# A change to a kernel

A Trainium2 kernel in raw Bass. Each change is traced through the code before it is run; then its result is given, and at the end why.

## The inputs

From the reference program:

~~~python
kernel_name = 'mk_perceiver_d2_seqx_r4_09e98b'
~~~

The reference program's inputs, by name, type and shape:

~~~text
x: float32 [8, 64, 256]
ctx_1024: float32 [8, 1024, 256]
fside_Bx16xSxS2_0: float32 [8, 16, 64, 1024]
L0_xattn_Wq: float32 [256, 256]
L0_xattn_Wk: float32 [256, 256]
L0_xattn_Wv: float32 [256, 256]
L0_xattn_Wo: float32 [256, 256]
L0_xattn_W1: float32 [1024, 256]
L0_xattn_b1: float32 [1024]
L0_xattn_W2: float32 [256, 1024]
L0_xattn_b2: float32 [256]
L0_xattn_g1: float32 [256]
L0_xattn_be1: float32 [256]
L0_xattn_g2: float32 [256]
L0_xattn_be2: float32 [256]
L0_attn_Ww: float32 [256, 256]
L0_attn_Wr: float32 [256, 256]
L0_attn_decay: float32 [4]
L0_attn_log_alpha: float32 [4]
L0_ffn_Wg: float32 [8, 256, 1024]
L0_ffn_Wu: float32 [8, 256, 1024]
L0_ffn_Wd: float32 [8, 1024, 256]
L1_xattn_Wq: float32 [256, 1024]
L1_xattn_Wkv: float32 [256, 2048]
L1_xattn_Wout: float32 [1024, 256]
L1_xattn_bout: float32 [256]
L1_attn_W_qkv: float32 [768, 256]
L1_attn_W_proj: float32 [256, 256]
L1_attn_b_proj: float32 [256]
L1_attn_ln_gamma: float32 [256]
L1_attn_ln_beta: float32 [256]
L1_attn_spatial_centers: float32 [256, 2]
L1_ffn_Wr: float32 [8, 256]
L1_ffn_br: float32 [8]
L1_ffn_W1: float32 [8, 1024, 256]
L1_ffn_b1: float32 [8, 1024]
L1_ffn_W2: float32 [8, 256, 1024]
L1_ffn_b2: float32 [8, 256]
~~~

## The kernel

This version passes the check below. Parts that the changes do not touch are left out, as marked.

~~~python
import numpy as np
import concourse.bass as bass
from concourse import mybir
from concourse.alu_op_type import AluOpType as ALU
F32 = mybir.dt.float32
F32R = mybir.dt.float32r
ACT = mybir.ActivationFunctionType
AX = mybir.AxisListType
P = 128
B, S, D = 8, 64, 256
TOK = B * S
NT = TOK // P
KC = D // P
KEYS = 1024
KT = KEYS // P
H, DK = 16, 16
FF, FC = 1024, 8
NEXP = 8
MH, MD = 4, 64
LEVELS = 6
XH, XD = 16, 64
GRP, GI = 8, 8
GM = KEYS // S
EPS = 1e-5
BIG = 1e30
def const_layout():
    p = np.arange(P)[:, None]
    c = np.arange(P)[None, :]
    c8 = np.arange(8)[None, :]
    i, j = c, p
    same = (i // S) == (j // S)
    parts = {
# ... lines 33 to 36 left out
        "half2": ((p % 32) // DK == np.arange(2)[None, :]),
        "group": np.where(p % GI == c % GI, 0.0, -BIG),
        "upper": same & (i > j),
        "dist": np.where(same & (i > j), i - j, 0),
        "low0": same & (p % 2 == 1) & (c == p - 1),
        "first": np.broadcast_to(8.0 - c8, (P, 8)),
        "rowsel": np.concatenate([np.broadcast_to(p == e, (P, P)) for e in range(NEXP)], 1),
    }
    for k in range(LEVELS):
        s = 2 ** k
        parts[f"up{k}"] = (i // (2 * s) == j // (2 * s)) & (i // s % 2 == 1) & (j // s % 2 == 0)
    at, where, cols = 0, {}, []
    for name, a in parts.items():
# ... lines 50 to 54 left out
CONST_AT, CONST = const_layout()
NVEC = 8
V_B2, V_G2, V_BE2, V_BOUT, V_BPROJ, V_LNG, V_LNB, V_RBR = range(NVEC)
TILES = [("V", n) for n in range(4)] + [("T", u, g) for u in range(6) for g in range(2)]
TILES += [("K", n) for n in range(4)] + [("T", u, g) for u in (6, 7) for g in range(2)]
def tile_bank(*tile):
    return 4 + TILES.index(tile) % 3
class Chain:
    def __init__(self, eng, sem):
        self.eng, self.sem, self.base, self.n = eng, sem, 0, 0
    def add(self, ins):
        self.n += 1
        return ins.then_inc(self.sem, 1)
    def sync(self):
        self.eng.wait_ge(self.sem, self.base + self.n)
    def step(self, ins):
        self.add(ins)
        self.sync()
    def enter(self, i, per):
        self.before, self.per = self.base + self.n, per
        self.base, self.n = i * per + self.before, 0
    def leave(self, times):
        assert self.n == self.per, self.n
        self.base, self.n = self.before + times * self.per, 0
def perceiver(nc, A, out):
    sems = {}
    def sem(name):
        if name not in sems:
            sems[name] = nc.alloc_semaphore(name)
        return sems[name]
    def sb(name, *shape):
        return nc.alloc_sbuf_tensor(name, [P, *shape], F32)
    consts = sb("consts", CONST.shape[1])
    x_tok = sb("x_tok", NT, D)
    xn_tok = sb("xn_tok", NT, D)
    y_tok = sb("y_tok", NT, D)
    tmp_tok = sb("tmp_tok", NT, D)
    xnT = sb("xnT", KC, TOK)
# ... lines 93 to 96 left out
    hT = sb("hT", FC, TOK)
    xnT_h = nc.alloc_sbuf_tensor("xnT_h", [P, KC, TOK], F32R)
    xnT_l = nc.alloc_sbuf_tensor("xnT_l", [P, KC, TOK], F32R)
    arena_base = nc.sbuf_base
    arena = sb("arena", 36000)
    PS = nc.alloc_psum_tensor("PS", [P, 8, 512], F32)
    def C(name):
        a, b = CONST_AT[name]
        return consts[:, a:b]
    class Carve:
        def __init__(self, at=0):
            self.at = at
        def __call__(self, *shape):
            n = int(np.prod(shape))
            v = arena[:, self.at:self.at + n]
            self.at += n
            assert self.at <= 36000, self.at
            if len(shape) == 1:
                return v
            names = "abcd"[:len(shape)]
            return v.rearrange(f"p ({' '.join(names)}) -> p {' '.join(names)}",
                               **{k: s for k, s in zip(names[1:], shape[1:])})
    def carve_r(carve, name, *shape):
        t = nc.alloc_sbuf_tensor_at(name, [P, *shape], F32R, offset=arena_base + 4 * carve.at)
        carve.at += int(np.prod(shape))
        assert carve.at <= 36000, carve.at
        return t
    def wide(ap):
        return ap.bitcast(F32)
    def bank(n, k=1):
        return PS[:, n:n + k, :].rearrange("p a b -> p (a b)")
    def bcast(ap, axis, shape):
        return ap.unsqueeze(axis).to_broadcast([ap.shape[0], *shape])
    def settle(eng, name):
        eng.sem_inc(sem(f"waited_{name}"), 1)
    stats = small[:, 0:24].rearrange("p (t s) -> p t s", t=NT)
    mv = small[:, 24:32].rearrange("p (t s) -> p t s", t=NT)
    var_eps, std, rstd = small[:, 32:36], small[:, 36:40], small[:, 40:44]
    zero8 = small[:, 64:64 + P]
# ... lines 136 to 142 left out
    ca.at = after_w
# ... lines 144 to 159 left out
    MT, IT, T, TT, CT, X = (cb(MH, NT, P) for _ in range(6))
# ... lines 161 to 164 left out
    CW = 6 * P
# ... lines 166 to 172 left out
    U = cd(KC, XH, TOK)
# ... lines 174 to 183 left out
    ve = ce(NT, D)
    Ze = ce(NT, H, S)
    Pz = ce(NT, H, P)
    PzT = ce(2, H, P)
    mxe, rse, rie = ce(NT, H), ce(NT, H), ce(NT, H)
    cf = Carve()
    wf1 = [cf(KC, FF) for _ in range(2)]
    wf2 = [cf(FC, D) for _ in range(2)]
    bf1 = [cf(FC) for _ in range(2)]
    wrt, b2f = cf(KC, NEXP), cf(D)
    rel = cf(2, TOK)
    logit, eq8, oh8 = cf(NT, NEXP), cf(NT, NEXP), cf(NT, NEXP)
    top = cf(NT)
    ohT = cf(TOK)
    chosen = cf(NEXP, TOK)
    def ln_dve(dve, ch, k, src, dst):
        for t in range(NT):
            ch.add(dve.bn_stats(stats[:, t, :], src[:, t, :]))
        ch.sync()
        for t in range(NT):
            ch.add(dve.bn_aggr(mv[:, t, :], stats[:, t, :]))
        ch.sync()
        dve.tensor_scalar_add(var_eps, mv[:, :, 1], EPS).then_inc(sem("ln_var"), 1)
        dve.wait_ge(sem("ln_std"), k)
        ch.step(dve.reciprocal(rstd, std))
        for t in range(NT):
            last = dve.tensor_scalar(dst[:, t, :], src[:, t, :], mv[:, t, 0:1], rstd[:, t:t + 1],
                                     ALU.subtract, ALU.mult)
            if t < NT - 1:
                ch.add(last)
        return last
    def ln_act(act, k):
        act.wait_ge(sem("ln_var"), k)
        act.activation(std, var_eps, ACT.Sqrt).then_inc(sem("ln_std"), 1)
    def tr_pe(pe, k, src, b0=0):
        pe.wait_ge(sem("tr_src"), k)
        for kc in range(KC):
            for t in range(NT):
                last = pe.transpose(PS[:, b0 + kc, t * P:(t + 1) * P],
                                    src[:, t, kc * P:(kc + 1) * P], C("ident"))
            last.then_inc(sem("tr_ps"), 1)
    def tr_dve(dve, k, dst, b0=0, affine=None):
        dve.wait_ge(sem("tr_ps"), 2 * k - 1)
        if affine:
            dve.tensor_scalar(dst[:, 0], bank(b0), cols[:, 0:1], cols[:, 2:3], ALU.mult,
                              ALU.add).then_inc(sem("tr_sb"), 1)
        else:
            dve.tensor_copy(dst[:, 0], bank(b0)).then_inc(sem("tr_sb"), 1)
    def tr_act(act, k, dst, b0=0, affine=None):
        act.wait_ge(sem("tr_ps"), 2 * k)
        if affine:
            act.activation(dst[:, 1], bank(b0 + 1), ACT.Identity, scale=cols[:, 1:2],
                           bias=cols[:, 3:4]).then_inc(sem("tr_sb"), 1)
        else:
            act.copy(dst[:, 1], bank(b0 + 1)).then_inc(sem("tr_sb"), 1)
    def split_act(act, k, b0=0):
        act.wait_ge(sem("tr_ps"), 2 * k)
        for kc in range(KC):
            act.copy(xnT_h[:, kc], bank(b0 + kc)).then_inc(sem("tr_h"), 1)
    def split_dve(dve, n, b0=0):
        for kc in range(KC):
            dve.wait_ge(sem("tr_h"), 2 * n + kc - 1)
            dve.tensor_tensor(xnT_l[:, kc], bank(b0 + kc), wide(xnT_h[:, kc]), ALU.subtract)\
               .then_inc(sem("tr_l"), 1)
    def mm3(pe, out, a, b, start=True, stop=True):
        pe.matmul(out, a[0], b[0], start=start, stop=False)
        pe.matmul(out, a[0], b[1], start=False, stop=False)
        return pe.matmul(out, a[1], b[0], start=False, stop=stop)
    def tok_mm(pe, lhsT, rhs, b0, s, n=D):
        kk = lhsT.shape[1]
        for t in range(NT):
            for k in range(kk):
                last = pe.matmul(PS[:, b0 + t // 2, (t % 2) * D:(t % 2) * D + n],
                                 lhsT[:, k, t * P:(t + 1) * P], rhs[:, k, 0:n],
                                 start=k == 0, stop=k == kk - 1)
            if t % 2:
                last.then_inc(s, 1)
    def two(ap, i):
        return ap[:, 2 * i:2 * i + 2, :].rearrange("p a b -> p (a b)")
    def vec(i):
        return bcast(vecs[:, i, :], 1, (2, D))
    def pair(ap, i):
        return ap[:, 2 * i:2 * i + 2, :]
    def bankpair(b):
        return PS[:, b, :].rearrange("p (a b) -> p a b", a=2)
    with nc.Block() as block:
        @block.sync
        def _(sp):
            sp.dma_start(x_tok[:], A["x"].rearrange("(t p) d -> p t d", p=P)).then_inc(sem("in_x"), 16)
            sp.dma_start(consts[:], A["consts"]).then_inc(sem("in_const"), 16)
            def w_in(dst, src, s):
                sp.dma_start(dst, src.rearrange("(k p) n -> p k n", p=P)).then_inc(sem(s), 16)
# ... lines 276 to 297 left out
            with sp.Fori(0, NEXP // 2) as i:
                for e2 in range(2):
                    sp.wait_ge(sem("c_wl"), i * 16 + 8 * e2 + 8)
                    settle(sp, "sp")
                    sp.dma_start(stage[e2], A["wall"][bass.ds(i * 2 + e2, 1)].rearrange("a p c n -> p (a c) n"))\
                      .then_inc(sem(f"c_w{e2}"), 16)
            sp.wait_ge(sem("x_tok"), 3)
            w_in(wq1, A["wq1"], "in_wq1")
            w_in(wkT1, A["wkT1"], "in_wk1")
            w_in(wv1, A["wv1"], "in_wvo1")
            w_in(wo1, A["wo1"], "in_wvo1")
            with sp.Fori(0, B) as b:
# ... lines 310 to 315 left out
                sp.dma_start(ctxG, A["ctxG"][bass.ds(b, 1)].rearrange("a p g n -> p (a g) n"))\
                  .then_inc(sem("d_ctxG"), 16)
            sp.wait_ge(sem("x_tok"), 4)
            w_in(wqkv, A["wqkv"], "in_wqkv")
            w_in(wproj, A["wproj"], "in_wproj")
            sp.wait_ge(sem("x_tok"), 5)
            w_in(wrt, A["wrt"], "in_wrt")
            sp.dma_start(b2f[0:NEXP], A["b2f"]).then_inc(sem("in_wrt"), 16)
            with sp.Fori(0, NEXP // 2) as i:
                for e2 in range(2):
                    sp.wait_ge(sem(f"f_wfree{e2}"), i + 1)
                    settle(sp, "sp")
                    e = bass.ds(i * 2 + e2, 1)
                    for dst, src in ((wf1, "w1f"), (wf2, "w2f")):
                        sp.dma_start(dst[e2], A[src][e].rearrange("a (k p) n -> p (a k) n", p=P))\
                          .then_inc(sem(f"f_w{e2}"), 16)
                    sp.dma_start(bf1[e2], A["b1f"][e].rearrange("a p n -> (a p) n"))\
                      .then_inc(sem(f"f_w{e2}"), 16)
            sp.wait_ge(sem("x_tok"), 6)
            sp.dma_start(out.rearrange("(t p) d -> p t d", p=P), x_tok[:]).then_inc(sem("stored"), 16)
            sp.wait_ge(sem("stored"), 16)
        @block.tensor
        def _(pe):
            pe.sem_inc(sem("a_tps"), 16)
            for e2 in range(2):
                pe.sem_inc(sem(f"f_wfree{e2}"), 1)
            pe.sem_inc(sem("d_sim"), 1)
            pe.sem_inc(sem("d_w"), 1)
            pe.sem_inc(sem("c_dn"), 4)
            pe.sem_inc(sem("f_dn"), 4)
            pe.wait_ge(sem("in_const"), 16)
            tr_pe(pe, 1, xn_tok)
            pe.wait_ge(sem("in_wq0"), 16)
            pe.wait_ge(sem("tr_sb"), 2)
            for mo in range(KC):
                for ki in range(KC):
                    last = pe.matmul(bank(2 + mo), wq0[:, ki, mo * P:(mo + 1) * P], xnT[:, ki],
                                     start=ki == 0, stop=ki == KC - 1)
                last.then_inc(sem("a_qps"), 1)
            def tile_free(b, *tile, keys=True):
                at = TILES.index(tile)
                back = 3
                while not keys and TILES[at - back][0] == "K":
                    back += 3
                old, ob = TILES[at - back], b if at >= back else b - 1
                if old[0] == "V":
                    pe.wait_ge(sem("a_vev"), ob * 4 + old[1] + 1)
                elif old[0] == "K":
                    pe.wait_ge(sem("a_kl"), (ob + 1) * 4 + old[1] + 1)
                else:
                    pe.wait_ge(sem(f"a_tev{old[2]}"), ob * 8 + old[1] + 3)
            def keys(b, free=lambda n: None):
                pe.wait_ge(sem("a_cl"), b * 2 + 3)
                for n in range(4):
                    free(n)
                    for ki in range(KC):
                        w, c = slice((n // 2) * P, (n // 2 + 1) * P), slice((n % 2) * 512, (n % 2 + 1) * 512)
                        last = mm3(pe, bank(tile_bank("K", n)), (wk_h[:, ki, w], wk_l[:, ki, w]),
                                   (ctx_h[:, ki, c], ctx_l[:, ki, c]), ki == 0, ki == KC - 1)
                    last.then_inc(sem("a_kps"), 1)
            def weighted(b, kc):
                for g in range(2):
                    pe.wait_ge(sem(f"a_tev{g}"), b * 8 + 4 * kc + 6)
                pe.wait_ge(sem("a_ot"), b * 2 + kc + 1)
                for kt in range(KT):
                    for j in range(4):
# ... lines 382 to 390 left out
                def scores(u):
                    if u % 4 == 0:
                        pe.wait_ge(sem("a_kl"), b * 4 + (2 if u < 4 else 4))
                        pe.wait_ge(sem("a_qz"), b * 4 + (2 if u < 4 else 4))
                    pe.wait_ge(sem("a_z"), b * 8 + u + 1)
                    kc, j = u // 4, u % 4
                    q = [t[:, kc, 2 * j:2 * j + 2, :].rearrange("p a b -> p (a b)") for t in (qz_h, qz_l)]
                    for half in range(2):
                        c = slice(half * 512, (half + 1) * 512)
                        last = mm3(pe, bank(2 * (u % 2) + half), q, (kT_h[:, kc, c], kT_l[:, kc, c]))
                    last.then_inc(sem("a_s"), 1)
                def transposes(u):
                    pe.wait_ge(sem("a_exp"), b * 8 + u + 1)
                    for g in range(2):
                        tile_free(b, "T", u, g, keys=not last_batch)
                        n = tile_bank("T", u, g)
                        for c in range(4):
                            last = pe.transpose(PS[:, n, c * P:(c + 1) * P],
                                                ring[:, u, (4 * g + c) * P:(4 * g + c + 1) * P], C("ident"))
                        last.then_inc(sem("a_tps"), 1)
# ... lines 411 to 435 left out
            def first_free(n):
                if n == 3:
                    pe.wait_ge(sem("a_kl"), 1)
# ... lines 439 to 517 left out
                def down(s):
                    pe.wait_ge(sem("c_hl"), i * 16 + s + 1)
                    for t in range(NT):
                        tk = slice(t * P, (t + 1) * P)
                        last = mm3(pe, PS[:, 4 + t, 0:D], (h_h[:, s % 4, tk], h_l[:, s % 4, tk]),
                                   (w_h[:, s % 4, 4 * P:], w_l[:, s % 4, 4 * P:]), False, False)
                    last.then_inc(sem("c_dn"), 1)
# ... lines 525 to 545 left out
            def q_mm(c):
                if c >= 2:
                    pe.wait_ge(sem("d_qa"), c - 1)
                    pe.wait_ge(sem("d_qd"), c - 1)
                for ki in range(KC):
                    last = pe.matmul(bank(c % 2), wq1[:, ki, c * P:(c + 1) * P], xnT[:, ki],
                                     start=ki == 0, stop=ki == KC - 1)
                last.then_inc(sem("d_q"), 1)
# ... lines 554 to 645 left out
            pe.wait_ge(sem("in_wrt"), 32)
            for t in range(NT):
                for ki in range(KC):
                    last = pe.matmul(PS[:, 2, t * NEXP:(t + 1) * NEXP], xnT[:, ki, t * P:(t + 1) * P],
                                     wrt[:, ki, :], start=ki == 0, stop=ki == KC - 1)
            last.then_inc(sem("f_log"), 1)
            pe.wait_ge(sem("f_oh"), 1)
            for t in range(NT):
                last = pe.transpose(PS[0:NEXP, 3, t * P:(t + 1) * P], oh8[:, t, :], C("ident"))
            last.then_inc(sem("f_oht"), 1)
            pe.wait_ge(sem("f_ohs"), 1)
            for e in range(NEXP):
                if e >= 2:
                    pe.wait_ge(sem("f_ch"), e - 1)
                a, _ = CONST_AT["rowsel"]
                pe.matmul(bank(e % 2), consts[0:NEXP, a + e * P:a + (e + 1) * P], ohT[0:NEXP],
                          start=True, stop=True).then_inc(sem("f_sel"), 1)
            pe.wait_ge(sem("f_ch"), NEXP)
            for t in range(NT):
                pe.matmul(PS[:, 4 + t, 0:D], ohT[0:NEXP, t * P:(t + 1) * P], b2f[0:NEXP],
                          start=True, stop=False)
            with pe.Fori(0, NEXP // 2) as i:
                def down(s):
                    pe.wait_ge(sem("f_hd"), i * 16 + s + 5)
                    for t in range(NT):
                        last = pe.matmul(PS[:, 4 + t, 0:D], hT[:, s % 4, t * P:(t + 1) * P],
                                         wf2[s // 8][:, s % 8, :], start=False, stop=False)
                    last.then_inc(sem("f_dn"), 1)
                    if s % 8 == 7:
                        pe.drain().then_inc(sem(f"f_wfree{s // 8}"), 1)
                for s in range(16):
                    e2, c = s // 8, s % 8
                    if c == 0:
                        pe.wait_ge(sem(f"f_w{e2}"), i * 48 + 48)
                    pe.wait_ge(sem("f_hd"), i * 16 + s + 1)
                    for ki in range(KC):
                        last = pe.matmul(bank(s % 4), wf1[e2][:, ki, c * P:(c + 1) * P], xnT[:, ki],
                                         start=ki == 0, stop=ki == KC - 1)
                    last.then_inc(sem("f_up"), 1)
                    if s >= 2:
                        down(s - 2)
                down(14)
                down(15)
            for t in range(NT):
                last = pe.matmul(PS[:, 4 + t, 0:D], zero8[0:NEXP], b2f[0:NEXP], start=False, stop=True)
            last.then_inc(sem("f_done"), 1)
        @block.scalar
        def _(act):
            act.sem_inc(sem("a_tev1"), 2)
            ln_act(act, 1)
            tr_act(act, 1, xnT)
# ... lines 697 to 699 left out
            for mo in range(KC):
                act.wait_ge(sem("a_qsb"), mo + 1)
                act.copy(q_h[:, mo], qT0[:, mo]).then_inc(sem("a_qh"), 1)
            act.wait_ge(sem("in_wkv0"), 32)
            act.copy(wk_h[:], wk0).then_inc(sem("a_wkvh"), 1)
            act.copy(wv_h[:], wv0).then_inc(sem("a_wkvh"), 1)
            def context(b, ki):
                act.wait_ge(sem("a_ctx_in"), b * 16 + 16)
                act.copy(ctx_h[:, ki], ctxT0[:, ki]).then_inc(sem("a_ch"), 1)
            def keys(b):
                for n in range(4):
                    act.wait_ge(sem("a_kps"), b * 4 + n + 1)
                    act.copy(kT_h[:, n // 2, (n % 2) * 512:(n % 2 + 1) * 512], bank(tile_bank("K", n)))\
                       .then_inc(sem("a_kh"), 1)
            def batch(b, last_batch=False):
                def exps(u):
                    act.wait_ge(sem("a_z"), b * 8 + u + 3)
                    act.activation(ring[:, u, :], ring[:, u, :], ACT.Exp, bias=nmax0[:, u:u + 1], scale=-1.0,
                                   accum_out=rsum0[:, u:u + 1]).then_inc(sem("a_exp"), 1)
                def evac(u):
                    act.wait_ge(sem("a_tps"), b * 16 + 2 * u + 18)
                    act.copy(pT[:, u % 4, 4:8, :].rearrange("p a b -> p (a b)"), bank(tile_bank("T", u, 1)))\
                       .then_inc(sem("a_tev1"), 1)
# ... lines 723 to 782 left out
            def weights(i, s):
                if s % 8 == 0:
                    act.wait_ge(sem(f"c_w{s // 8 % 2}"), (i + s // 16) * 16 + 16)
                act.wait_ge(sem("c_dn"), i * 16 + s + 1)
                act.copy(w_h[:, s % 4, :], stage[s // 8 % 2][:, s % 8, :]).then_inc(sem("c_wh"), 1)
            def experts(i, last_two=False):
                for s in range(16):
                    act.wait_ge(sem("c_g"), i * 16 + s + 1)
                    act.activation(sg[:, s % 2, :], bank(s % 2), ACT.Silu).then_inc(sem("c_sg"), 1)
                    if not (last_two and s >= 14):
                        weights(i, s + 2)
                    act.wait_ge(sem("c_hd"), i * 16 + s + 3)
                    act.wait_ge(sem("c_dn"), i * 16 + s + 1)
                    act.copy(h_h[:, s % 4, :], hm[:, s % 2, :]).then_inc(sem("c_hh"), 1)
# ... lines 797 to 804 left out
            for c in range(FC):
# ... lines 806 to 812 left out
                for h2 in range(2):
                    act.wait_ge(sem("d_u1"), 2 * c + h2 + 1)
                    act.copy(U[:, 1, 2 * c + h2, :], bank(3 + 2 * h2)).then_inc(sem("d_ue1"), 1)
            with act.Fori(0, B) as b:
                for hf in range(2):
                    act.wait_ge(sem("d_z"), b * 2 + hf + 1)
                    act.activation(Z[:, hf], Z[:, hf], ACT.Exp).then_inc(sem("d_e"), 1)
                for hf in range(2):
                    act.wait_ge(sem("d_t"), b * 2 + hf + 1)
                    act.copy(PTx[:, hf].rearrange("p a b -> p (a b)"), bank(2 + hf)).then_inc(sem("d_te"), 1)
                for hf in range(2):
                    act.wait_ge(sem("d_w"), b * 4 + hf * 2 + 3)
# ... lines 825 to 827 left out
            for c in range(FC):
                act.wait_ge(sem("d_o"), c + 1)
                act.copy(hT[:, c, :], bank(c % 2)).then_inc(sem("d_oe"), 1)
            ln_act(act, 7)
            tr_act(act, 8, xnT)
# ... lines 833 to 835 left out
            for i in range(2):
                act.wait_ge(sem("e_v"), i + 1)
                act.copy(two(ve, i), bank(6 + i)).then_inc(sem("e_qsb"), 1)
            for n in range(2 * NT):
                act.wait_ge(sem("e_z"), n + 1)
# ... lines 841 to 844 left out
                act.copy(PzT[:, n // 4 % 2, 4 * (n % 4):4 * (n % 4) + 4, :].rearrange("p a b -> p (a b)"),
                         bank(n % 4)).then_inc(sem("e_te"), 1)
            tr_act(act, 9, aT)
            ln_act(act, 8)
            ln_act(act, 9)
            tr_act(act, 10, xnT)
            act.wait_ge(sem("f_oht"), 1)
            act.copy(ohT[0:NEXP], PS[0:NEXP, 3, :]).then_inc(sem("f_ohs"), 1)
            for e in range(NEXP):
                act.wait_ge(sem("f_sel"), e + 1)
                act.copy(chosen[:, e, :], bank(e % 2)).then_inc(sem("f_ch"), 1)
            with act.Fori(0, NEXP // 2) as i:
                for s in range(16):
                    if s % 8 == 0:
                        act.wait_ge(sem(f"f_w{s // 8}"), i * 48 + 48)
                    act.wait_ge(sem("f_up"), i * 16 + s + 1)
                    act.wait_ge(sem("f_hd"), i * 16 + s + 3)
                    act.activation(rel[:, s % 2, :], bank(s % 4), ACT.Relu, bias=bf1[s // 8][:, s % 8:s % 8 + 1])\
                       .then_inc(sem("f_rel"), 1)
        @block.vector
        def _(dve):
            ch = Chain(dve, sem("dve_own"))
            dve.sem_inc(sem("a_z"), 2)
            dve.sem_inc(sem("a_tev0"), 2)
            dve.sem_inc(sem("a_ot"), 1)
            dve.sem_inc(sem("c_hd"), 2)
            dve.sem_inc(sem("a_cl"), 1)
            dve.sem_inc(sem("c_wl"), 16)
            dve.sem_inc(sem("f_hd"), 4)
            dve.memset(zero8, 0.0).then_inc(sem("c_zero"), 1)
            dve.wait_ge(sem("in_x"), 16)
            ln_dve(dve, ch, 1, x_tok, xn_tok).then_inc(sem("tr_src"), 1)
            tr_dve(dve, 1, xnT)
            def context(b, ki):
                dve.wait_ge(sem("a_ch"), b * 2 + ki + 1)
                dve.tensor_tensor(ctx_l[:, ki], ctxT0[:, ki], wide(ctx_h[:, ki]), ALU.subtract)\
                   .then_inc(sem("a_cl"), 1)
            def keys(b, also=lambda n: None):
                for n in range(4):
                    c = slice((n % 2) * 512, (n % 2 + 1) * 512)
                    dve.wait_ge(sem("a_kh"), b * 4 + n + 1)
                    dve.tensor_tensor(kT_l[:, n // 2, c], bank(tile_bank("K", n)), wide(kT_h[:, n // 2, c]),
                                      ALU.subtract).then_inc(sem("a_kl"), 1)
                    also(n)
            def queries(b, n):
                part, z = ((q_h, qz_h), (q_l, qz_l))[n % 2]
                dve.tensor_tensor(z[:, n // 2], bcast(wide(part[:, n // 2, bass.ds(b * S, S)]), 1, (8, S)),
                                  bcast(C("head8"), 2, (8, S)), ALU.mult).then_inc(sem("a_qz"), 1)
            def inverse(b, kc):
                dve.wait_ge(sem("a_exp"), b * 8 + 4 * kc + 4)
                ch.step(dve.reciprocal(rinv0, rsum0[:, 4 * kc:4 * kc + 4]))
                dve.tensor_tensor(rdiag, bcast(rinv0, 2, (4, 32)), bcast(C("pair32"), 1, (4, 32)),
                                  ALU.mult).then_inc(sem("a_rl"), 1)
            def outputs(b, kc):
                dve.wait_ge(sem("a_pv"), b * 2 + kc + 1)
                ch.step(dve.tensor_scalar(osel, PS[:, 7, 0:S], C("half2")[:, 0:1], None, ALU.mult))
                ch.step(dve.scalar_tensor_tensor(osel2, PS[:, 7, S:2 * S], C("half2")[:, 1:2], osel,
                                                 ALU.mult, ALU.add))
                dve.tensor_tensor(aT[:, kc, bass.ds(b * S, S)], osel2, PS[:, 7, P:P + S], ALU.mult)\
                   .then_inc(sem("a_ot"), 1)
            def batch(b, first=False, last_batch=False):
                def scores(u):
                    dve.wait_ge(sem("a_s"), b * 8 + u + 1)
                    dve.wait_ge(sem(f"a_bias_in{u}"), b * 16 + 16)
                    if not last_batch:
                        settle(dve, "dve")
                    dve.tensor_tensor_reduce(out=ring[:, u, :], in0=bank(2 * (u % 2), 2), in1=ring[:, u, :],
                                             scale=-1.0, scalar=3e38, op0=ALU.add, op1=ALU.min,
                                             accum_out=nmax0[:, u:u + 1]).then_inc(sem("a_z"), 1)
                def evac(u):
                    dve.wait_ge(sem("a_tps"), b * 16 + 2 * u + 17)
                    dve.tensor_copy(pT[:, u % 4, 0:4, :].rearrange("p a b -> p (a b)"), bank(tile_bank("T", u, 0)))\
                       .then_inc(sem("a_tev0"), 1)
# ... lines 918 to 975 left out
            dve.tensor_tensor(x_tok[:], x_tok[:], y_tok[:], ALU.add).then_inc(sem("x_tok"), 1)
            dve.wait_ge(sem("x_tok"), 1)
# ... lines 978 to 1010 left out
                ch.add(dve.tensor_tensor(T[:, h], tiles(C("ident")), T[:, h], ALU.subtract))
                ch.step(dve.tensor_tensor(TT[:, h], MT[:, h], tiles(C("up0")), ALU.mult))
                ch.step(dve.tensor_tensor(TT[:, h], tiles(C("ident")), TT[:, h], ALU.subtract))
# ... lines 1014 to 1041 left out
            dve.sem_inc(sem("x_tok"), 1)
            ln_dve(dve, ch, 5, x_tok, xn_tok).then_inc(sem("tr_src"), 1)
            def weights(i, s):
                dve.wait_ge(sem("c_wh"), i * 16 + s + 1)
                dve.tensor_tensor(w_l[:, s % 4, :], stage[s // 8 % 2][:, s % 8, :], wide(w_h[:, s % 4, :]),
                                  ALU.subtract).then_inc(sem("c_wl"), 1)
            def experts(i, last_two=False):
                for s in range(16):
                    dve.wait_ge(sem("c_sg"), i * 16 + s + 1)
                    dve.wait_ge(sem("c_u"), i * 16 + s + 1)
                    dve.tensor_tensor(hm[:, s % 2, :], bank(2 + s % 2), sg[:, s % 2, :], ALU.mult)\
                       .then_inc(sem("c_hd"), 1)
                    if not (last_two and s >= 14):
                        weights(i, s + 2)
                    dve.wait_ge(sem("c_hh"), i * 16 + s + 1)
                    dve.tensor_tensor(h_l[:, s % 4, :], hm[:, s % 2, :], wide(h_h[:, s % 4, :]), ALU.subtract)\
                       .then_inc(sem("c_hl"), 1)
# ... lines 1059 to 1068 left out
            dve.sem_inc(sem("x_tok"), 1)
# ... lines 1070 to 1118 left out
            dve.sem_inc(sem("x_tok"), 1)
# ... lines 1120 to 1159 left out
            dve.sem_inc(sem("x_tok"), 1)
            ln_dve(dve, ch, 9, x_tok, xn_tok).then_inc(sem("tr_src"), 1)
            tr_dve(dve, 10, xnT)
            dve.wait_ge(sem("f_log"), 1)
            router_b = bcast(vecs[:, V_RBR, 0:NEXP], 1, (NT, NEXP))
            ch.step(dve.tensor_tensor(logit, PS[:, 2, 0:NT * NEXP].rearrange("p (t e) -> p t e", t=NT), router_b,
                                      ALU.add))
            ch.step(dve.reduce_max(top, logit, axis=AX.X))
            ch.step(dve.tensor_tensor(eq8, logit, bcast(top, 2, (NT, NEXP)), ALU.is_equal))
            ch.step(dve.tensor_tensor(eq8, eq8, bcast(C("first"), 1, (NT, NEXP)), ALU.mult))
            ch.step(dve.reduce_max(top, eq8, axis=AX.X))
            dve.tensor_tensor(oh8, eq8, bcast(top, 2, (NT, NEXP)), ALU.is_equal).then_inc(sem("f_oh"), 1)
            dve.wait_ge(sem("f_ch"), NEXP)
            with dve.Fori(0, NEXP // 2) as i:
                for s in range(16):
                    dve.wait_ge(sem("f_rel"), i * 16 + s + 1)
                    dve.wait_ge(sem("f_dn"), i * 16 + s + 1)
                    dve.tensor_tensor(hT[:, s % 4, :], rel[:, s % 2, :],
                                      chosen[:, bass.ds(i * 2 + s // 8, 1), :].rearrange("p a n -> p (a n)"), ALU.mult)\
                       .then_inc(sem("f_hd"), 1)
            dve.wait_ge(sem("f_done"), 1)
            for t in range(NT):
                ch.add(dve.tensor_tensor(x_tok[:, t, :], PS[:, 4 + t, 0:D], x_tok[:, t, :], ALU.add))
            ch.sync()
            dve.sem_inc(sem("x_tok"), 1)
def kernel(**inputs):
    import concourse.bacc as bacc
    from concourse.bass_utils import run_bass_kernel_spmd as run
    a = {k: np.asarray(v) for k, v in inputs.items()}
    t = lambda k: np.ascontiguousarray(a[k].T)
    ctx = a["ctx_1024"]
    cols = np.concatenate([
        a["L0_xattn_g1"].reshape(KC, P).T, a["L0_xattn_be1"].reshape(KC, P).T,
        a["L0_xattn_b1"].reshape(FC, P).T,
        np.broadcast_to(a["L0_attn_decay"], (P, MH)), np.broadcast_to(a["L0_attn_log_alpha"], (P, MH))], 1)
    vecs = np.zeros((NVEC, D), np.float32)
    for i, k in enumerate(["L0_xattn_b2", "L0_xattn_g2", "L0_xattn_be2", "L1_xattn_bout", "L1_attn_b_proj",
                           "L1_attn_ln_gamma", "L1_attn_ln_beta"]):
        vecs[i] = a[k]
    vecs[V_RBR, :NEXP] = a["L1_ffn_br"]
    arrays = {
        "x": a["x"].reshape(TOK, D), "bias": a["fside_Bx16xSxS2_0"], "consts": CONST,
        "ctxT": ctx.transpose(0, 2, 1),
        "ctxG": ctx.reshape(B, GM, GRP, GI, D).transpose(0, 1, 3, 2, 4).reshape(B, P, GRP, D),
        "wq0": t("L0_xattn_Wq"), "wk0": t("L0_xattn_Wk"), "wv0": t("L0_xattn_Wv"), "wo0": t("L0_xattn_Wo"),
        "w1_0": t("L0_xattn_W1"), "w2_0": t("L0_xattn_W2"), "ww": t("L0_attn_Ww"), "wr": t("L0_attn_Wr"),
        "wall": np.concatenate(
            [a[k].reshape(NEXP, KC, P, FC, P).transpose(0, 2, 3, 1, 4).reshape(NEXP, P, FC, KC * P)
             for k in ("L0_ffn_Wg", "L0_ffn_Wu")]
            + [a["L0_ffn_Wd"].reshape(NEXP, FC, P, D).transpose(0, 2, 1, 3)], 3),
        "wq1": a["L1_xattn_Wq"], "wkT1": a["L1_xattn_Wkv"][:, :XH * XD].T, "wv1": a["L1_xattn_Wkv"][:, XH * XD:],
        "wo1": a["L1_xattn_Wout"], "wqkv": t("L1_attn_W_qkv"), "wproj": t("L1_attn_W_proj"),
        "wrt": t("L1_ffn_Wr"), "b2f": a["L1_ffn_b2"],
        "w1f": a["L1_ffn_W1"].transpose(0, 2, 1), "w2f": a["L1_ffn_W2"].transpose(0, 2, 1),
        "b1f": a["L1_ffn_b1"].reshape(NEXP, FC, P).transpose(0, 2, 1),
        "cols": cols, "vecs": vecs,
    }
    nc = bacc.Bacc("TRN2", target_bir_lowering=False, num_devices=1)
    A, sent = {}, {}
    for k, v in arrays.items():
        v = np.ascontiguousarray(v)
        sent[f"in_{k}"] = v
        A[k] = nc.dram_tensor(f"in_{k}", v.shape, mybir.dt.from_np(v.dtype), kind="ExternalInput").ap()
    out = nc.dram_tensor("out", (TOK, D), F32, kind="ExternalOutput").ap()
    perceiver(nc, A, out)
    r = run(nc, [sent], core_ids=[0])
    return r.results[0]["out"].reshape(B, S, D)
~~~

## The check

Each version is built for the chip and then run in the instruction-level simulator with its race detector on. The run must end, and the outputs must be finite and agree with the reference within bounds. A version can fail by a data race, a semaphore race, a deadlock, NaN or inf, wrong values, a read of memory that it has not written, or a refusal by the build. The simulator fills memory that was never written with NaN and refuses most reads of bytes that still belong to an earlier tile. The race detector takes semaphore waits and drains, with what follows from them, as order. Queue order serves between TensorE's matmuls and transposes, except in the row-tile case below; on another engine it does not order a compute instruction's write after an earlier compute instruction's read, whatever the distance. It also counts as data races, when nothing orders them, two engines on one PSUM bank and 32-partition quadrant, reads included; two matmuls from different row tiles of one tiling mode into one bank and quadrant; and two Pool instructions in which different Q7 cores both read or both write the same 16 partitions, the cores being counted from each operand's start partition. A wait on an engine's compute instruction covers its earlier compute instructions. Most reads of SBUF or PSUM bytes last written under another tensor's name are refused, padding included.

## Change 1, to the kernel above

~~~diff
--- before.py
+++ after.py
@@ -16,6 +16,8 @@
 H, DK = 16, 16
 FF, FC = 1024, 8
 NEXP = 8
+NB = NT + NEXP - 1
+ROW1 = KC * FF + FC * D + FC
 MH, MD = 4, 64
 LEVELS = 6
 XH, XD = 16, 64
@@ -40,7 +42,15 @@
         "dist": np.where(same & (i > j), i - j, 0),
         "low0": same & (p % 2 == 1) & (c == p - 1),
         "first": np.broadcast_to(8.0 - c8, (P, 8)),
-        "rowsel": np.concatenate([np.broadcast_to(p == e, (P, P)) for e in range(NEXP)], 1),
+        "ones": np.ones((P, P)),
+        "earlier": (p < c),
+        "column": np.broadcast_to(c, (P, P)),
+        "row": p,
+        "full": np.broadcast_to(P * np.arange(NT), (P, NT)),
+        "before": np.broadcast_to((P * (c8.T > c8)).reshape(1, -1), (P, NEXP * NEXP)),
+        "upto": np.broadcast_to((P * (c8.T >= c8)).reshape(1, -1), (P, NEXP * NEXP)),
+        "block": np.broadcast_to(P * np.arange(NB), (P, NB)),
+        "slot": p + P * np.arange(NB),
     }
     for k in range(LEVELS):
         s = 2 ** k
@@ -117,6 +127,7 @@
             return v.rearrange(f"p ({' '.join(names)}) -> p {' '.join(names)}",
                                **{k: s for k, s in zip(names[1:], shape[1:])})
     def carve_r(carve, name, *shape):
+        carve.at += -(arena_base // 4 + carve.at) % 8
         t = nc.alloc_sbuf_tensor_at(name, [P, *shape], F32R, offset=arena_base + 4 * carve.at)
         carve.at += int(np.prod(shape))
         assert carve.at <= 36000, carve.at
@@ -187,15 +198,29 @@
     PzT = ce(2, H, P)
     mxe, rse, rie = ce(NT, H), ce(NT, H), ce(NT, H)
     cf = Carve()
-    wf1 = [cf(KC, FF) for _ in range(2)]
-    wf2 = [cf(FC, D) for _ in range(2)]
-    bf1 = [cf(FC) for _ in range(2)]
+    wblk = cf(3, ROW1)
+    wf1 = [wblk[:, j, 0:KC * FF].rearrange("p (k n) -> p k n", k=KC) for j in range(3)]
+    wf2 = [wblk[:, j, KC * FF:KC * FF + FC * D].rearrange("p (k n) -> p k n", k=FC) for j in range(3)]
+    bf1 = [wblk[:, j, KC * FF + FC * D:] for j in range(3)]
     wrt, b2f = cf(KC, NEXP), cf(D)
-    rel = cf(2, TOK)
     logit, eq8, oh8 = cf(NT, NEXP), cf(NT, NEXP), cf(NT, NEXP)
     top = cf(NT)
-    ohT = cf(TOK)
-    chosen = cf(NEXP, TOK)
+    ohT8 = cf(TOK)
+    over, blocks8 = cf(NEXP, NT), cf(NEXP)
+    ends3, ends, starts3, starts = cf(NEXP, NEXP), cf(NEXP), cf(NEXP, NEXP), cf(NEXP)
+    ended, owner, owner_row = cf(NB, NEXP), cf(NB), cf(NB)
+    place3, place = cf(NT, NEXP), cf(NT)
+    rel_place = cf(NB, NT)
+    placed = cf(NT, P)
+    placeT = cf(TOK)
+    xg = cf(KC, P)
+    hb = cf(FC, P)
+    xn_h, xn_l = carve_r(cf, "xn_h", NT, D), carve_r(cf, "xn_l", NT, D)
+    pick = carve_r(cf, "pick", 3, NT, P)
+    pickT = carve_r(cf, "pickT", 3, TOK)
+    yb_h, yb_l = carve_r(cf, "yb_h", D), carve_r(cf, "yb_l", D)
+    rows = nc.alloc_sbuf_tensor_at("rows", [P, NB], mybir.dt.int32, offset=arena_base + 4 * cf.at)
+    cf(NB)
     def ln_dve(dve, ch, k, src, dst):
         for t in range(NT):
             ch.add(dve.bn_stats(stats[:, t, :], src[:, t, :]))
@@ -321,28 +346,24 @@
             sp.wait_ge(sem("x_tok"), 5)
             w_in(wrt, A["wrt"], "in_wrt")
             sp.dma_start(b2f[0:NEXP], A["b2f"]).then_inc(sem("in_wrt"), 16)
-            with sp.Fori(0, NEXP // 2) as i:
-                for e2 in range(2):
-                    sp.wait_ge(sem(f"f_wfree{e2}"), i + 1)
-                    settle(sp, "sp")
-                    e = bass.ds(i * 2 + e2, 1)
-                    for dst, src in ((wf1, "w1f"), (wf2, "w2f")):
-                        sp.dma_start(dst[e2], A[src][e].rearrange("a (k p) n -> p (a k) n", p=P))\
-                          .then_inc(sem(f"f_w{e2}"), 16)
-                    sp.dma_start(bf1[e2], A["b1f"][e].rearrange("a p n -> (a p) n"))\
-                      .then_inc(sem(f"f_w{e2}"), 16)
             sp.wait_ge(sem("x_tok"), 6)
             sp.dma_start(out.rearrange("(t p) d -> p t d", p=P), x_tok[:]).then_inc(sem("stored"), 16)
             sp.wait_ge(sem("stored"), 16)
+        @block.gpsimd
+        def _(pool):
+            pool.wait_ge(sem("f_rows"), 1)
+            for k in range(NB):
+                if k >= 3:
+                    pool.wait_ge(sem("f_dn"), k - 2)
+                pool.indirect_dma_start(wblk[:, k % 3, :], None, A["wf"],
+                                        bass.IndirectOffsetOnAxis(ap=rows[:, k:k + 1], axis=0))\
+                    .then_inc(sem(f"f_w{k % 3}"), 16)
         @block.tensor
         def _(pe):
             pe.sem_inc(sem("a_tps"), 16)
-            for e2 in range(2):
-                pe.sem_inc(sem(f"f_wfree{e2}"), 1)
             pe.sem_inc(sem("d_sim"), 1)
             pe.sem_inc(sem("d_w"), 1)
             pe.sem_inc(sem("c_dn"), 4)
-            pe.sem_inc(sem("f_dn"), 4)
             pe.wait_ge(sem("in_const"), 16)
             tr_pe(pe, 1, xn_tok)
             pe.wait_ge(sem("in_wq0"), 16)
@@ -649,45 +670,71 @@
                     last = pe.matmul(PS[:, 2, t * NEXP:(t + 1) * NEXP], xnT[:, ki, t * P:(t + 1) * P],
                                      wrt[:, ki, :], start=ki == 0, stop=ki == KC - 1)
             last.then_inc(sem("f_log"), 1)
-            pe.wait_ge(sem("f_oh"), 1)
+            pe.wait_ge(sem("f_oh8"), 1)
+            for t in range(NT + 1):
+                for t2 in range(min(t + 1, NT)):
+                    last = pe.matmul(PS[:, 4, t * NEXP:(t + 1) * NEXP], C("earlier" if t2 == t else "ones"),
+                                     oh8[:, t2, :], start=t2 == 0, stop=t2 == min(t, NT - 1))
+            last.then_inc(sem("f_count"), 1)
             for t in range(NT):
                 last = pe.transpose(PS[0:NEXP, 3, t * P:(t + 1) * P], oh8[:, t, :], C("ident"))
             last.then_inc(sem("f_oht"), 1)
+            def gather(k, j):
+                pe.wait_ge(sem("f_pick"), k + 1)
+                for kc in range(KC):
+                    for t in range(NT):
+                        for part in (xn_h, xn_l):
+                            last = pe.matmul(PS[:, 0, kc * P:(kc + 1) * P], part[:, t, kc * P:(kc + 1) * P],
+                                             pick[:, j, t, :], start=t == 0 and part is xn_h,
+                                             stop=t == NT - 1 and part is xn_l)
+                last.then_inc(sem("f_x"), 1)
+            def scatter(k, j):
+                pe.wait_ge(sem("f_yl"), k + 1)
+                pe.wait_ge(sem("f_pickT"), k + 1)
+                for t in range(NT):
+                    for part in (yb_h, yb_l):
+                        pe.matmul(PS[:, 6 + t // 2, (t % 2) * D:(t % 2 + 1) * D],
+                                  pickT[:, j, t * P:(t + 1) * P], part[:], start=False, stop=False)
+            def step(i, j, first=False, last_step=False):
+                k = i * 3 + j
+                pe.wait_ge(sem(f"f_w{j}"), i * 16 + 16)
+                pe.wait_ge(sem("f_xg"), k + 1)
+                for c in (0, 4, 1, 5, 2, 6, 3, 7):
+                    for ki in range(KC):
+                        last = pe.matmul(PS[:, 1 + c // 4, (c % 4) * P:(c % 4 + 1) * P],
+                                         wf1[j][:, ki, c * P:(c + 1) * P], xg[:, ki, :],
+                                         start=ki == 0, stop=ki == KC - 1)
+                    last.then_inc(sem("f_upd" if c // 4 else "f_upa"), 1)
+                if not first:
+                    scatter(k - 1, (j + 2) % 3)
+                if not last_step:
+                    gather(k + 1, (j + 1) % 3)
+                for n, c in enumerate((0, 4, 1, 5, 2, 6, 3, 7)):
+                    pe.wait_ge(sem("f_hd" if c // 4 else "f_ha"), k * 4 + c % 4 + 1)
+                    last = pe.matmul(PS[:, 5, 0:D], hb[:, c, :], wf2[j][:, c, :], start=n == 0, stop=n == FC - 1)
+                last.then_inc(sem("f_dn"), 1)
+            pe.wait_ge(sem("f_xnl"), 1)
+            gather(0, 0)
+            pe.wait_ge(sem("f_placed"), 1)
+            pe.matmul(bank(4), C("ones"), placed.rearrange("p a b -> p (a b)"), start=True, stop=True)\
+              .then_inc(sem("f_place"), 1)
             pe.wait_ge(sem("f_ohs"), 1)
-            for e in range(NEXP):
-                if e >= 2:
-                    pe.wait_ge(sem("f_ch"), e - 1)
-                a, _ = CONST_AT["rowsel"]
-                pe.matmul(bank(e % 2), consts[0:NEXP, a + e * P:a + (e + 1) * P], ohT[0:NEXP],
-                          start=True, stop=True).then_inc(sem("f_sel"), 1)
-            pe.wait_ge(sem("f_ch"), NEXP)
             for t in range(NT):
-                pe.matmul(PS[:, 4 + t, 0:D], ohT[0:NEXP, t * P:(t + 1) * P], b2f[0:NEXP],
-                          start=True, stop=False)
-            with pe.Fori(0, NEXP // 2) as i:
-                def down(s):
-                    pe.wait_ge(sem("f_hd"), i * 16 + s + 5)
-                    for t in range(NT):
-                        last = pe.matmul(PS[:, 4 + t, 0:D], hT[:, s % 4, t * P:(t + 1) * P],
-                                         wf2[s // 8][:, s % 8, :], start=False, stop=False)
-                    last.then_inc(sem("f_dn"), 1)
-                    if s % 8 == 7:
-                        pe.drain().then_inc(sem(f"f_wfree{s // 8}"), 1)
-                for s in range(16):
-                    e2, c = s // 8, s % 8
-                    if c == 0:
-                        pe.wait_ge(sem(f"f_w{e2}"), i * 48 + 48)
-                    pe.wait_ge(sem("f_hd"), i * 16 + s + 1)
-                    for ki in range(KC):
-                        last = pe.matmul(bank(s % 4), wf1[e2][:, ki, c * P:(c + 1) * P], xnT[:, ki],
-                                         start=ki == 0, stop=ki == KC - 1)
-                    last.then_inc(sem("f_up"), 1)
-                    if s >= 2:
-                        down(s - 2)
-                down(14)
-                down(15)
-            for t in range(NT):
-                last = pe.matmul(PS[:, 4 + t, 0:D], zero8[0:NEXP], b2f[0:NEXP], start=False, stop=True)
+                if t % 2 == 0:
+                    pe.matmul(bank(6 + t // 2), zero8, two(xn_tok, 0), start=True, stop=False)
+                pe.matmul(PS[:, 6 + t // 2, (t % 2) * D:(t % 2 + 1) * D], ohT8[0:NEXP, t * P:(t + 1) * P],
+                          b2f[0:NEXP], start=False, stop=False)
+            step(0, 0, first=True)
+            step(0, 1)
+            step(0, 2)
+            with pe.Fori(1, NB // 3) as i:
+                for j in range(3):
+                    step(i, j)
+            step(NB // 3, 0)
+            step(NB // 3, 1, last_step=True)
+            scatter(NB - 1, 1)
+            for i in range(2):
+                last = pe.matmul(bank(6 + i), zero8, two(xn_tok, 0), start=False, stop=True)
             last.then_inc(sem("f_done"), 1)
         @block.scalar
         def _(act):
@@ -848,19 +895,39 @@
             ln_act(act, 8)
             ln_act(act, 9)
             tr_act(act, 10, xnT)
+            act.copy(xn_h[:].rearrange("p a b -> p (a b)"), xn_tok[:].rearrange("p a b -> p (a b)"))\
+               .then_inc(sem("f_xnh"), 1)
             act.wait_ge(sem("f_oht"), 1)
-            act.copy(ohT[0:NEXP], PS[0:NEXP, 3, :]).then_inc(sem("f_ohs"), 1)
-            for e in range(NEXP):
-                act.wait_ge(sem("f_sel"), e + 1)
-                act.copy(chosen[:, e, :], bank(e % 2)).then_inc(sem("f_ch"), 1)
-            with act.Fori(0, NEXP // 2) as i:
-                for s in range(16):
-                    if s % 8 == 0:
-                        act.wait_ge(sem(f"f_w{s // 8}"), i * 48 + 48)
-                    act.wait_ge(sem("f_up"), i * 16 + s + 1)
-                    act.wait_ge(sem("f_hd"), i * 16 + s + 3)
-                    act.activation(rel[:, s % 2, :], bank(s % 4), ACT.Relu, bias=bf1[s // 8][:, s % 8:s % 8 + 1])\
-                       .then_inc(sem("f_rel"), 1)
+            act.copy(ohT8[0:NEXP], PS[0:NEXP, 3, :]).then_inc(sem("f_ohs"), 1)
+            def tokens(k):
+                act.wait_ge(sem("f_x"), k + 1)
+                act.copy(xg.rearrange("p a b -> p (a b)"), PS[:, 0, 0:KC * P]).then_inc(sem("f_xg"), 1)
+            def result(k):
+                act.wait_ge(sem("f_dn"), k + 1)
+                act.copy(yb_h[:], PS[:, 5, 0:D]).then_inc(sem("f_yh"), 1)
+            def step(i, j, first=False, last_step=False):
+                k = i * 3 + j
+                if not first:
+                    result(k - 1)
+                act.wait_ge(sem(f"f_w{j}"), i * 16 + 16)
+                for c in range(4):
+                    act.wait_ge(sem("f_upa"), k * 4 + c + 1)
+                    act.activation(hb[:, c, :], PS[:, 1, c * P:(c + 1) * P], ACT.Relu, bias=bf1[j][:, c:c + 1])\
+                       .then_inc(sem("f_ha"), 1)
+                if not last_step:
+                    tokens(k + 1)
+            tokens(0)
+            act.wait_ge(sem("f_place"), 1)
+            act.copy(placeT, bank(4)).then_inc(sem("f_placeT"), 1)
+            step(0, 0, first=True)
+            step(0, 1)
+            step(0, 2)
+            with act.Fori(1, NB // 3) as i:
+                for j in range(3):
+                    step(i, j)
+            step(NB // 3, 0)
+            step(NB // 3, 1, last_step=True)
+            result(NB - 1)
         @block.vector
         def _(dve):
             ch = Chain(dve, sem("dve_own"))
@@ -870,7 +937,6 @@
             dve.sem_inc(sem("c_hd"), 2)
             dve.sem_inc(sem("a_cl"), 1)
             dve.sem_inc(sem("c_wl"), 16)
-            dve.sem_inc(sem("f_hd"), 4)
             dve.memset(zero8, 0.0).then_inc(sem("c_zero"), 1)
             dve.wait_ge(sem("in_x"), 16)
             ln_dve(dve, ch, 1, x_tok, xn_tok).then_inc(sem("tr_src"), 1)
@@ -1168,18 +1234,68 @@
             ch.step(dve.tensor_tensor(eq8, logit, bcast(top, 2, (NT, NEXP)), ALU.is_equal))
             ch.step(dve.tensor_tensor(eq8, eq8, bcast(C("first"), 1, (NT, NEXP)), ALU.mult))
             ch.step(dve.reduce_max(top, eq8, axis=AX.X))
-            dve.tensor_tensor(oh8, eq8, bcast(top, 2, (NT, NEXP)), ALU.is_equal).then_inc(sem("f_oh"), 1)
-            dve.wait_ge(sem("f_ch"), NEXP)
-            with dve.Fori(0, NEXP // 2) as i:
-                for s in range(16):
-                    dve.wait_ge(sem("f_rel"), i * 16 + s + 1)
-                    dve.wait_ge(sem("f_dn"), i * 16 + s + 1)
-                    dve.tensor_tensor(hT[:, s % 4, :], rel[:, s % 2, :],
-                                      chosen[:, bass.ds(i * 2 + s // 8, 1), :].rearrange("p a n -> p (a n)"), ALU.mult)\
-                       .then_inc(sem("f_hd"), 1)
+            dve.tensor_tensor(oh8, eq8, bcast(top, 2, (NT, NEXP)), ALU.is_equal).then_inc(sem("f_oh8"), 1)
+            dve.wait_ge(sem("f_xnh"), 1)
+            dve.tensor_tensor(xn_l[:], xn_tok[:], wide(xn_h[:]), ALU.subtract).then_inc(sem("f_xnl"), 1)
+            dve.wait_ge(sem("f_count"), 1)
+            ch.step(dve.tensor_tensor(over, bcast(PS[:, 4, NT * NEXP:(NT + 1) * NEXP], 2, (NEXP, NT)),
+                                      bcast(C("full"), 1, (NEXP, NT)), ALU.is_gt))
+            ch.step(dve.reduce_sum(blocks8, over, axis=AX.X))
+            square = lambda ap: ap.rearrange("p (a b) -> p a b", a=NEXP)
+            ch.add(dve.tensor_tensor(ends3, bcast(blocks8, 1, (NEXP, NEXP)), square(C("upto")), ALU.mult))
+            ch.step(dve.tensor_tensor(starts3, bcast(blocks8, 1, (NEXP, NEXP)), square(C("before")), ALU.mult))
+            ch.add(dve.reduce_sum(ends, ends3, axis=AX.X))
+            ch.step(dve.reduce_sum(starts, starts3, axis=AX.X))
+            ch.add(dve.tensor_tensor(ended, bcast(ends, 1, (NB, NEXP)), bcast(C("block"), 2, (NB, NEXP)), ALU.is_le))
+            ch.step(dve.tensor_tensor(place3, PS[:, 4, 0:NT * NEXP].rearrange("p (t e) -> p t e", t=NT),
+                                      bcast(starts, 1, (NT, NEXP)), ALU.add))
+            ch.add(dve.reduce_sum(owner, ended, axis=AX.X))
+            ch.step(dve.tensor_tensor(place3, place3, oh8, ALU.mult))
+            ch.step(dve.tensor_scalar(owner, owner, float(NEXP - 1), float(P), ALU.min, ALU.mult))
+            ch.step(dve.tensor_scalar(owner_row, owner, C("row")[:, 0:1], None, ALU.add))
+            dve.tensor_copy(rows[:], owner_row).then_inc(sem("f_rows"), 1)
+            ch.step(dve.reduce_sum(place, place3, axis=AX.X))
+            ch.step(dve.tensor_tensor(rel_place, bcast(place, 1, (NB, NT)), bcast(C("block"), 2, (NB, NT)),
+                                      ALU.subtract))
+            def picks(k, j):
+                dve.tensor_tensor(pick[:, j], bcast(C("column"), 1, (NT, P)),
+                                  bcast(rel_place[:, bass.ds(k, 1), :].rearrange("p a t -> p (a t)"), 2, (NT, P)),
+                                  ALU.is_equal).then_inc(sem("f_pick"), 1)
+            def picksT(k, j):
+                dve.tensor_tensor(pickT[:, j, :], placeT, C("slot")[:, bass.ds(k, 1)].to_broadcast([P, TOK]),
+                                  ALU.is_equal).then_inc(sem("f_pickT"), 1)
+            def result(k):
+                dve.wait_ge(sem("f_yh"), k + 1)
+                dve.tensor_tensor(yb_l[:], PS[:, 5, 0:D], wide(yb_h[:]), ALU.subtract).then_inc(sem("f_yl"), 1)
+            def step(i, j, first=False, last_steps=False):
+                k = i * 3 + j
+                if not first:
+                    result(k - 1)
+                dve.wait_ge(sem(f"f_w{j}"), i * 16 + 16)
+                for c in range(4):
+                    dve.wait_ge(sem("f_upd"), k * 4 + c + 1)
+                    dve.tensor_scalar(hb[:, 4 + c, :], PS[:, 2, c * P:(c + 1) * P], bf1[j][:, 4 + c:5 + c], 0.0,
+                                      ALU.add, ALU.max).then_inc(sem("f_hd"), 1)
+                if not last_steps:
+                    picks(k + 2, (j + 2) % 3)
+                picksT(k, j)
+            picks(0, 0)
+            dve.tensor_tensor(placed, bcast(C("ident"), 1, (NT, P)), bcast(place, 2, (NT, P)), ALU.mult)\
+               .then_inc(sem("f_placed"), 1)
+            picks(1, 1)
+            dve.wait_ge(sem("f_placeT"), 1)
+            step(0, 0, first=True)
+            step(0, 1)
+            step(0, 2)
+            with dve.Fori(1, NB // 3) as i:
+                for j in range(3):
+                    step(i, j)
+            step(NB // 3, 0, last_steps=True)
+            step(NB // 3, 1, last_steps=True)
+            result(NB - 1)
             dve.wait_ge(sem("f_done"), 1)
-            for t in range(NT):
-                ch.add(dve.tensor_tensor(x_tok[:, t, :], PS[:, 4 + t, 0:D], x_tok[:, t, :], ALU.add))
+            for i in range(2):
+                ch.add(dve.tensor_tensor(two(x_tok, i), bank(6 + i), two(x_tok, i), ALU.add))
             ch.sync()
             dve.sem_inc(sem("x_tok"), 1)
 def kernel(**inputs):
@@ -1210,8 +1326,10 @@
         "wq1": a["L1_xattn_Wq"], "wkT1": a["L1_xattn_Wkv"][:, :XH * XD].T, "wv1": a["L1_xattn_Wkv"][:, XH * XD:],
         "wo1": a["L1_xattn_Wout"], "wqkv": t("L1_attn_W_qkv"), "wproj": t("L1_attn_W_proj"),
         "wrt": t("L1_ffn_Wr"), "b2f": a["L1_ffn_b2"],
-        "w1f": a["L1_ffn_W1"].transpose(0, 2, 1), "w2f": a["L1_ffn_W2"].transpose(0, 2, 1),
-        "b1f": a["L1_ffn_b1"].reshape(NEXP, FC, P).transpose(0, 2, 1),
+        "wf": np.concatenate(
+            [a["L1_ffn_W1"].reshape(NEXP, FF, KC, P).transpose(0, 3, 2, 1).reshape(NEXP * P, KC * FF),
+             a["L1_ffn_W2"].reshape(NEXP, D, FC, P).transpose(0, 3, 2, 1).reshape(NEXP * P, FC * D),
+             a["L1_ffn_b1"].reshape(NEXP, FC, P).transpose(0, 2, 1).reshape(NEXP * P, FC)], 1),
         "cols": cols, "vecs": vecs,
     }
     nc = bacc.Bacc("TRN2", target_bir_lowering=False, num_devices=1)
~~~

### Trace

1. Hunks in order.
 - Constants: NB = 4 + 8 - 1 = 11, ROW1 = 2048 + 2048 + 8 = 4104.
 - `const_layout`: "rowsel" goes; "ones", "earlier", "column", "row", "full", "before", "upto", "block", "slot" come.
 - `carve_r`: rounds its start up to 8 words.
 - Arena for the last phase: `wblk` in 3 slots with views wf1, wf2, bf1; routing scratch; xg, hb; float32r xn_h, xn_l, pick, pickT, yb_h, yb_l; int32 `rows`.
 - sync: the expert weight loop goes. gpsimd: 11 indirect DMAs with f_w0..2.
 - tensor: f_wfree and f_dn presets go; f_count (bank 4), gather (bank 0), up matmuls (banks 1, 2), down (bank 5), scatter (banks 6, 7).
 - scalar: xn_h, ohT8, placeT, `tokens`, `result`, Relu half.
 - vector: f_hd preset goes; routing arithmetic, picks, picksT, other Relu half, final add.
 - Host: "wf" replaces w1f, w2f, b1f.

2. Do the step counts match? Steps 0, 1, 2 come first. `Fori(1, NB // 3)` with NB // 3 = 3 gives i = 1, 2, so k = 3..8, then `step(3, 0)` and `step(3, 1)` are k = 9, 10. That is 11 on each engine and 11 DMAs. Picks 0 and 1 precede, and steps 0..8 add picks 2..10, so there are 11 f_pick increments. The counts agree. At most 4 + 7 = 11 blocks can be needed for 512 tokens with one expert each.

3. Space: 3 × 4104 = 12312 words, plus about 9,500 for the rest, is far below 36000. Consts shrink by 1024 - 539 columns. Parts of `const_layout` are left out, but the new entries are all 128 rows deep.

4. Routing arithmetic. At t = 0 the count matmul uses "earlier" (p < c), giving an exclusive rank; at t = 4 all four use "ones", giving totals. `over` compares the count with 0, 128, 256, 384, which is a ceiling. `upto` has a >= b, so `ends` is inclusive; `owner` counts ends <= 128k and is clamped to 7. `rows` is owner × 128 + p, at most 1023, inside wf's 1024 rows. Dependent DVE operations have `ch.step` between them, and `rows` is written under its own name before f_rows. The values hold.

5. Slot reuse of `wblk`. Pool waits `f_dn >= k - 2` for k >= 3; at k = 3 that is step 0's down. PE has by then consumed all f_ha and f_hd of step 0, so ACT and DVE have read bf1 and passed their f_w waits. `f_w{j}` therefore has one DMA in flight at a time, and `i * 16 + 16` is the full count the Trainium skill's DMA page asks for. Closed by `pool.wait_ge(sem("f_dn"), k - 2)`.

6. Pick and output buffers. Does picks(k + 2) overwrite slot (k - 1) % 3 under gather(k - 1)? DVE first runs `result(k - 1)`, waiting f_yh = k, which follows f_dn = k, which follows that gather. pickT slot k % 3 was read by scatter(k - 3) in step k - 2, also earlier than f_dn = k. yb_h for k is written after f_dn = k + 1, which lies behind scatter(k - 1) and its f_yl wait. These close.

7. Bank 0: gather(k + 1) is issued after `pe.wait_ge(sem("f_xg"), k + 1)`, so ACT's copy of block k is done. Bank 5: before down(k), scatter(k - 1) waits f_yl = k, and DVE's bank 5 read follows ACT's through f_yh. Bank 4: the place matmul waits f_placed, after the DVE reads. All are ordered.

8. Banks 1 and 2. PE runs `for c in (0, 4, 1, 5, 2, 6, 3, 7)` into `PS[:, 1 + c // 4, (c % 4) * P:(c % 4 + 1) * P]`, and increments f_upa or f_upd after each c. So c = 0, 1, 2, 3 all go to bank 1, in columns 0, 128, 256, 384; c = 4..7 likewise to bank 2. Does anything hold c = 1 until the reader of c = 0 is done?

9. Run k = 0. PE writes bank 1 columns 0..127 and sets f_upa to 1. ACT waits `f_upa >= k * 4 + c + 1` = 1 and runs Relu on `PS[:, 1, 0:128]`. PE goes on with c = 4 in bank 2 (f_upd = 1) and then c = 1 in bank 1 columns 128..255, with no wait between. The waits at the top of the step are f_w0 and f_xg only; f_ha is waited on only in the down loop, after all eight c, scatter and gather. ACT's read of bank 1, all four quadrants, and PE's write of the same bank and quadrants thus have no order in either direction.

10. Do disjoint columns excuse it? The Trainium skill's PSUM page says the collision is by bank and 32-partition quadrant, whatever the columns, and the check counts it as a data race. Interleaving 4 between 0 and 1 gives only some time and no order.

11. Bank 2 repeats it: DVE's `dve.tensor_scalar(hb[:, 4 + c, :], PS[:, 2, c * P:(c + 1) * P], ...)` waits f_upd = 1, while PE writes c = 5, 6 and 7 into bank 2 with no wait on f_hd. In a middle step k = 4, ACT starts at f_upa = 17 while PE has c = 1, 2, 3 still to issue; the last step k = 10 is the same. Between steps the reads are closed by the f_ha and f_hd waits of down, so the conflict lies within each step.

12. Remaining places. The accumulators of banks 6 and 7 are opened by the zero8 matmuls over all 512 columns and read only after f_done. Tensor operands pair float32 with float32 and float32r with float32r. Pool touches SBUF and DRAM only. No earlier fault appears in these.

13. The arithmetic, counts and buffer reuse hold on the printed lines. The unordered pair of PE writes and ACT or DVE reads in banks 1 and 2 exists on every schedule, from step 0. The forecast is a data race reported as a PSUM bank conflict, first in bank 1 between the up matmul of c = 1 and the Relu read of c = 0.

Verdict before the run: it fails with a data race (chance of passing: 4 in 100).

### Result

The version failed with a data race.

~~~text
PsumBankConflict: PSUM bank conflict (core 0): Activation READ(PS) and the earlier PE WRITE(PS) both use PSUM bank 1, partitions 0-31, and nothing orders them: the earlier instruction is PE instruction #4695 and engine Activation is only synchronized with PE instructions through #4687.
Prior Instruction I-2832 :  PE Matmult out=[dt.float32@PS_set+768:[[4096, 128], [1, 128]]] in=[dt.float32@arena_set+14722:[[36000, 128], [1, 128]], dt.float32@arena_set+1280:[[36000, 128], [1, 128]]] start_tensor_calc=False stop_tensor_calc=True tile_size=(128, 128) tile_position=(0, 0)  update:S[f_upa]++1
Current Instruction I-4166 : ACT Activation wait:S[f_upa]>=1 out=[dt.float32@arena_set+14850:[[36000, 128], [1, 128]]] in=[dt.float32@PS_set+512:[[4096, 128], [1, 128]], dt.float32@arena_set+4096:[[36000, 128], [1, 1]], 1, 0] func=ActivationFunctionType.Relu  update:S[f_ha]++1
~~~

## Trying a fix

Steps 8 and 9 found it. The PE write at `PS_set+768` is c = 2 in bank 1; Activation reads c = 0 at `PS_set+512`, synchronized with PE only through #4687. One cure: reads of c and writes of c + 1 in separate banks, and each reuse held by `f_ha` or `f_hd`.

~~~diff
--- before.py
+++ after.py
@@ -701,6 +701,8 @@
                 pe.wait_ge(sem("f_xg"), k + 1)
                 for c in (0, 4, 1, 5, 2, 6, 3, 7):
+                    if c % 4 >= 2:
+                        pe.wait_ge(sem("f_hd" if c // 4 else "f_ha"), k * 4 + c % 4 - 1)
                     for ki in range(KC):
-                        last = pe.matmul(PS[:, 1 + c // 4, (c % 4) * P:(c % 4 + 1) * P],
+                        last = pe.matmul(PS[:, 1 + c // 4 + 2 * (c % 2), (c % 4) * P:(c % 4 + 1) * P],
                                          wf1[j][:, ki, c * P:(c + 1) * P], xg[:, ki, :],
                                          start=ki == 0, stop=ki == KC - 1)
@@ -720,4 +722,5 @@
               .then_inc(sem("f_place"), 1)
             pe.wait_ge(sem("f_ohs"), 1)
+            pe.wait_ge(sem("f_placeT"), 1)
             for t in range(NT):
                 if t % 2 == 0:
@@ -913,5 +916,6 @@
                 for c in range(4):
                     act.wait_ge(sem("f_upa"), k * 4 + c + 1)
-                    act.activation(hb[:, c, :], PS[:, 1, c * P:(c + 1) * P], ACT.Relu, bias=bf1[j][:, c:c + 1])\
+                    act.activation(hb[:, c, :], PS[:, 1 + 2 * (c % 2), c * P:(c + 1) * P], ACT.Relu,
+                                   bias=bf1[j][:, c:c + 1])\
                        .then_inc(sem("f_ha"), 1)
                 if not last_step:
@@ -1275,5 +1279,6 @@
                 for c in range(4):
                     dve.wait_ge(sem("f_upd"), k * 4 + c + 1)
-                    dve.tensor_scalar(hb[:, 4 + c, :], PS[:, 2, c * P:(c + 1) * P], bf1[j][:, 4 + c:5 + c], 0.0,
+                    dve.tensor_scalar(hb[:, 4 + c, :], PS[:, 2 + 2 * (c % 2), c * P:(c + 1) * P],
+                                      bf1[j][:, 4 + c:5 + c], 0.0,
                                       ALU.add, ALU.max).then_inc(sem("f_hd"), 1)
                 if not last_steps:
~~~

ACT alternates banks 1 and 3, DVE banks 2 and 4. PE refills a bank only after the read of two chunks earlier; the waits in down close the step boundary. Bank 3 is free after `f_ohs`, bank 4 after the added `f_placeT` wait. The new waits need only chunks already issued, so no cycle appears. Each semaphore keeps its count. The remaining risk is a fault later in the steps that the first conflict hid, such as wrong values or a refused read. Chance of passing: 85 in 100.

The patched version passed the check.

The pass confirms that the bank conflict is gone and that the added waits cause no deadlock; the patched version was not run on a chip. It is a cure: neighbouring chunks use different banks, and a bank is refilled only after its read. It gives up PE's freedom to issue c = 2, 3, 6 and 7 ahead of the Relu reads of two chunks earlier, and it takes up banks 3 and 4 as well. No hunk was tested alone, the `f_placeT` wait included.

## Why change 1 failed

The deciding rule is the check's, and the Trainium skill's PSUM page agrees: two engines conflict by bank and 32-partition quadrant, disjoint columns included.

Before the change each chunk had a whole bank, `bank(s % 4)`, and PE waited `f_hd` at `i * 16 + s + 1`. With the preset of 4, that put the refill after the product of four chunks earlier, and so after its Relu read.

A chip would be harmed when the accesses overlap: the page reports PSUM_COLLISION, status 1004 and wrong data for readers. This kernel on a chip: not run.

The trace in hindsight. The forecast of a PSUM bank conflict in bank 1 was right. Step 9 decided it by finding no wait between the c = 0 increment and later bank 1 writes; step 10 applied the bank-and-quadrant rule.

Step 13 is false in "between the up matmul of c = 1 and the Relu read of c = 0": the reported write is c = 2. The cause is the same.

Step 11's bank 2 conflict has the same structure. The message does not name it, and the patched version lacks it, since DVE alternates banks 2 and 4 and PE waits `f_hd` before each refill.

The pass supports steps 2 and 4 to 7 on counts, routing and buffer reuse in the simulator. Step 3 rested partly on the left-out lines of `const_layout`, and its "about 9,500" is a miscount: the carves after `wblk` add up to about 9,200 words, still far below 36000.

To carry over. When a change packs several matmul outputs into one PSUM bank and signals after each, check that each access by another engine to that bank, in a 32-partition quadrant that the matmuls write, is ordered with every later write there, because disjoint columns do not separate the accesses.
